# A change to a kernel

A Trainium2 kernel in raw Bass. Each change is traced through the code before it is run; then its result is given, and at the end why.

## The inputs

From the reference program:

~~~python
kernel_name = 'mk_xattn_seq_d2_seqx_r4_1b2e32'
~~~

The reference program's inputs, by name, type and shape:

~~~text
x: float32 [16, 128, 512]
ctx_2048: float32 [16, 128, 512]
mask_BxS2_ik0: int32 [16, 128]
mask_Bx1xSxS2_ff0: float32 [16, 1, 128, 128]
L0_xattn_q_w: float32 [512, 512]
L0_xattn_q_b: float32 [512]
L0_xattn_kv_w: float32 [512, 1024]
L0_xattn_kv_b: float32 [1024]
L0_xattn_out_w: float32 [512, 512]
L0_xattn_out_b: float32 [512]
L0_xattn_postnorm_w: float32 [512]
L0_xattn_mlp_w1: float32 [512, 2048]
L0_xattn_mlp_b1: float32 [2048]
L0_xattn_mlp_w2: float32 [2048, 512]
L0_xattn_mlp_b2: float32 [512]
L1_xattn_Wq: float32 [512, 512]
L1_xattn_bq: float32 [512]
L1_xattn_Wk: float32 [512, 128]
L1_xattn_bk: float32 [128]
L1_xattn_Wv: float32 [512, 128]
L1_xattn_bv: float32 [128]
L1_xattn_Wo: float32 [512, 512]
L1_xattn_bo: float32 [512]
L1_xattn_gamma: float32 [512]
L1_xattn_beta: float32 [512]
~~~

## The kernel

This version passes the check below. Parts that the changes do not touch are left out, as marked.

~~~python
from contextlib import ExitStack
import concourse.bass as bass
from concourse import mybir
F32 = mybir.dt.float32
F32R = mybir.dt.float32r
I32 = mybir.dt.int32
ALU = mybir.AluOpType
ACT = mybir.ActivationFunctionType
AX = mybir.AxisListType
B, R, H = 16, 128, 512
P = 128
KC = H // P
# ... lines 13 to 18 left out
NEWTON = 3
# ... lines 20 to 26 left out
class Walk:
    def __init__(self, per_step):
        self.per_step, self.n, self.it, self.steps = per_step, dict.fromkeys(per_step, 0), None, 0
    def enter(self, it, steps):
        self.it, self.steps, self.entered = it, steps, dict(self.n)
    def leave(self, iterations):
# ... lines 33 to 36 left out
        self.it = None
    def so_far(self, name, slots=1, slot=0):
        before = (self.n[name] - slot + slots - 1) // slots
        if self.it is not None:
            assert self.per_step[name] * self.steps % slots == 0
            before = before + self.it * (self.per_step[name] * self.steps // slots)
# ... lines 43 to 45 left out
        before = self.so_far(name, slots, slot)
        self.n[name] += 1
        return slot, before
    def event(self, name):
        return self.use(name)[1] + 1
def by_chunk(weight):
    return weight.rearrange("(k p) n -> p k n", p=P)
class Staging:
# ... lines 54 to 73 left out
    def load(self, sp, u):
        before = self.sharing(u)[:-1]
        if before:
            sp.wait_ge(self.split, self.splits(before[-1] + 1))
        for parts, cols, frm in self.units[u][1]:
            to = self.view(u)[parts]
            sp.dma_start(to if cols is None else to[:, :, cols], frm).then_inc(self.loaded[self.slot(u)], 16)
    def prefetched(self, n):
        return range(self.first[n], self.first[n] + self.SLOTS)
    def take_hi(self, nc, act, u, targets):
        act.wait_ge(self.loaded[self.slot(u)], self.loads(u))
        for view, (hi, _) in targets:
# ... lines 86 to 100 left out
def xattn_kernel(nc, x, ctx_rows, key_mask, add_mask, q_w0, q_b0, kv_w0, kv_b0, out_w0, out_b0, post_w0,
                 w1, b1, w2, b2, Wq, bq, Wk, bk, Wv, bv, Wo, bo, gamma, beta, out):
    with ExitStack() as top:
        ident = top.enter_context(nc.sbuf_tensor("ident", [P, P], F32))
        between = top.enter_context(nc.sbuf_tensor("between", [P, KC, B * R], F32))
        S = [top.enter_context(nc.psum_tensor(f"S{j}", [P, 512], F32)) for j in range(SB)]
        J = [top.enter_context(nc.psum_tensor(f"J{j}", [P, 512], F32)) for j in range(2)]
        O = top.enter_context(nc.psum_tensor("O", [P, 512], F32))
        T = top.enter_context(nc.psum_tensor("T", [P, 512], F32))
# ... lines 110 to 131 left out
def attention(nc, top, staging, L, ident, between, banks, x, ctx_rows, mask, q_b, kv_b, o_b,
              norm_w, norm_b, out):
    S, J, O, T = banks
    st = ExitStack()
    def sb(name, shape, dt=F32):
        return st.enter_context(nc.sbuf_tensor(f"{name}_{L}", shape, dt))
    def sem(name):
        return top.enter_context(nc.semaphore(f"{name}_{L}"))
# ... lines 140 to 143 left out
    with st:
# ... lines 145 to 167 left out
            V = [sb(f"V{i}", [P, 2, H]) for i in range(2)]
            mrow = [sb(f"mrow{i}", [P, R], I32) for i in range(2)]
            madd = [sb(f"madd{i}", [P, keys]) for i in range(2)]
        else:
            Kn = sb("Kn", [P, KW])
            KT = [[sb(f"KT{i}{h}", [P, 2, R], F32R) for h in HALVES] for i in range(2)]
            V = [sb(f"V{i}", [P, SB, 2, 32]) for i in range(2)]
            madd = [sb(f"madd{i}", [P, R]) for i in range(2)]
        pr = [sb(f"pr{i}", [P, SB, 512]) for i in range(2)]
        nmax = [sb(f"nmax{i}", [P, SB * per_bank]) for i in range(2)]
        den = [sb(f"den{i}", [P, SB * per_bank]) for i in range(2)]
        rec = [sb(f"rec{i}", [P, SB * per_bank]) for i in range(2)]
        pT = sb("pT", [P, SB, 512])
        aT = [[sb(f"aT{i}{h}", [P, KC, R], F32R) for h in HALVES] for i in range(1 + L)]
        res = sb("res", [P, H])
# ... lines 183 to 188 stand in the diff
        mask_loaded = [sem(f"mask_loaded{i}") for i in range(2)]
        stored = [sem(f"stored{i}") for i in range(2)]
        J_full = [sem(f"J_full{i}") for i in range(2)]
        J_taken = [sem(f"J_taken{i}") for i in range(2)]
# ... lines 193 to 208 stand in the diff
            ks = slice(2 * u, 2 * u + 2)
            targets[u0 + u] = [(whole, [w_[:, ks, :] for w_ in wq])]
            targets[staging.first[2 * L + 1] - 2 + u] = [(whole, [w_[:, ks, :] for w_ in wo])]
        if L == 0:
            def take(n):
                return lambda staged: staged.rearrange("p k (f two) -> p k f two", two=2)[:, :, :, n]
            for k in range(KC):
                targets[u0 + 2 + k] = [(take(n), [w_[:, k:k + 1, :] for w_ in ww]) for n, ww in enumerate((wk, wv))]
        else:
            targets[u0 + 2] = [(whole, [w_[:, :, :] for w_ in wkv])]
        end = staging.first[2 * L + 1]
        WEIGHTS = dict(query=range(u0, u0 + 2), key=range(u0 + 2, end - 2), out=range(end - 2, end))
        def prologue(do):
            do["residual"](0, 0)
            for kind in range(2):
                do["turn"](0, 0, kind)
                do["turn_low"](0, 0, kind)
# ... lines 226 to 235 left out
                for c in range(2, KC):
                    do["key"](0, 0, c)
            else:
                do["turn_key"](0, 0)
                do["weights"](WEIGHTS["out"])
            do["projected"](0, 0)
            for pair in range(2):
                do["scores"](0, 0, 0, pair)
                do["mask"](0, 0, 0, pair)
            if L == 0:
                for kind in range(2):
                    do["value"](0, 0, kind)
            for j in range(SB):
                do["exp"](0, 0, 0, j)
            for kind in range(2):
# ... lines 251 to 257 stand in the diff
                    do["exp"](b, s, 0, j)
            exp(0)
            exp(1)
            if L == 0 and behind:
                do["probs"](b - 1, o, 1)
            if ahead:
                do["query"](b + 1, o)
            if L == 1 and behind:
                do["probs"](b - 1, o, 1)
            if L == 0:
                exp(2)
# ... lines 269 to 274 stand in the diff
            do["scores"](b, s, 1, 0)
            do["mask"](b, s, 1, 0)
            if L == 0 and ahead:
                do["turn_query"](b + 1, o)
                do["key"](b + 1, o, 0)
            if behind:
                do["values"](b - 1, o, 1)
            do["normalise"](b, s, 0, 1)
            if ahead:
                do["key"](b + 1, o, 1 - L)
            do["scores"](b, s, 1, 1)
            do["mask"](b, s, 1, 1)
            if L == 0 and ahead:
                do["key"](b + 1, o, 2)
                do["key"](b + 1, o, 3)
        def second_round(do, b, s, ahead, turned, behind):
            o = 1 - s
            do["exp"](b, s, 1, 0)
            if L == 0:
                if behind:
                    do["output"](b - 1, o)
                do["exp"](b, s, 1, 1)
                do["probs"](b, s, 0)
                do["exp"](b, s, 1, 2)
                do["normalise"](b, s, 1, 0)
                do["exp"](b, s, 1, 3)
                if behind:
                    do["norm"](b - 1, o)
                if ahead:
                    do["value"](b + 1, o, 0)
                do["normalise"](b, s, 1, 1)
                if behind and ahead:
                    do["residual"](b + 1, o)
                if ahead:
                    do["projected"](b + 1, o)
                    do["scores"](b + 1, o, 0, 0)
                    do["mask"](b + 1, o, 0, 0)
                    do["value"](b + 1, o, 1)
                if turned:
                    do["turn"](b + 2, s, 0)
                if ahead:
                    do["scores"](b + 1, o, 0, 1)
                if turned:
                    do["turn_low"](b + 2, s, 0)
                    do["turn"](b + 2, s, 1)
                if ahead:
                    do["mask"](b + 1, o, 0, 1)
                if turned:
                    do["turn_low"](b + 2, s, 1)
                do["values"](b, s, 0)
                if behind:
                    do["finish"](b - 1, o)
            else:
                if ahead:
                    do["turn_key"](b + 1, o)
                if behind:
                    do["output"](b - 1, o)
                do["exp"](b, s, 1, 1)
                if turned:
                    do["turn"](b + 2, s, 0)
                do["probs"](b, s, 0)
                if turned:
                    do["turn"](b + 2, s, 1)
                do["exp"](b, s, 1, 2)
                do["normalise"](b, s, 1, 0)
                if turned:
                    do["turn_low"](b + 2, s, 0)
                    do["turn_low"](b + 2, s, 1)
# ... lines 343 to 348 stand in the diff
                    do["mask"](b + 1, o, 0, 0)
                do["normalise"](b, s, 1, 1)
                do["values"](b, s, 0)
# ... lines 352 to 382 stand in the diff
        with nc.Block() as block:
            @block.sync
            def _(sp):
                def load_rows(b, s):
                    sp.dma_start(rows[s][:, 0, :], ctx_rows[b]).then_inc(rows_loaded[s], 16)
                    if L == 0:
                        sp.dma_start(rows[s][:, 1, :], x[b]).then_inc(rows_loaded[s], 16)
                    else:
                        for a in range(2):
                            sp.dma_start(rows[s][:, 1, a * 256:(a + 1) * 256],
                                         between[:, 2 * s + a, bass.ds((b - s) * R, 256)])\
                                .then_inc(rows_loaded[s], 16)
                def load_mask(b, s):
                    if L == 0:
                        sp.dma_start(mrow[s][:, :], mask[b].partition_broadcast(P)).then_inc(mask_loaded[s], 16)
                    else:
                        sp.dma_start(madd[s][:, :], mask[b, 0]).then_inc(mask_loaded[s], 16)
                def load_next(b, s):
# ... lines 401 to 403 left out
                    sp.wait_ge(resid_ready, entries)
                    sp.wait_ge(hT_hi, halves)
                    load_rows(b + 2, s)
                    if L == 0:
                        sp.wait_ge(madd_ready, b + 1)
# ... lines 409 to 411 left out
                def store(b, s):
                    if L == 1:
                        sp.wait_ge(fin_ready, b + 1)
                        sp.dma_start(out[b], fin[s][:, :]).then_inc(stored[s], 16)
                if L == 1:
                    for s in range(2):
                        sp.nop().then_inc(stored[s], 16)
# ... lines 419 to 433 left out
                for to, frm in vectors:
                    sp.dma_start(to, frm.partition_broadcast(P)).then_inc(consts_loaded, 16)
# ... lines 436 to 444 left out
                with sp.Fori(0, (B - 4) // 2) as it:
                    for s in range(2):
                        load_next(it * 2 + s + 2, s)
                        store(it * 2 + s, s)
                for b in range(B - 4, B):
                    store(b, b % 2)
                if L == 1:
                    for s in range(2):
                        sp.wait_ge(stored[s], 16 * (B // 2 + 1))
            @block.gpsimd
            def _(pool):
                if L == 0:
                    pool.memset(ident[:, :], 0.0).then_inc(zeroed, 1)
                    for s in range(2):
                        pool.memset(madd[s][:, R:2 * R], 0.0).then_inc(zeroed, 1)
                    pool.wait_ge(zeroed, 3)
                    pool.affine_select(out=ident[:, :], in_=ident[:, :], compare_op=ALU.not_equal,
                                       fill=1.0, base=0, pattern=[[-1, P]], channel_multiplier=1)\
                        .then_inc(prepared, 1)
# ... lines 464 to 469 stand in the diff
                    pool.nop().then_inc(scaled, 1)
                def normalise(b, s, r, pair):
                    slot = r % 2
                    pool.wait_ge(rec_ready, w.event("pair"))
                    for j in (2 * pair, 2 * pair + 1):
                        part = pr[slot][:, j, :].rearrange("p (h k) -> p h k", k=keys)
                        by = rec[slot][:, j * per_bank:(j + 1) * per_bank]
                        pool.tensor_tensor(part, part, by.unsqueeze(2).broadcast_to([P, per_bank, keys]),
                                           ALU.mult).then_inc(normed, 1)
# ... lines 479 to 488 stand in the diff
                        pool.wait_ge(nrm_ready, b + 1)
                        pool.wait_ge(stored[s], (n + 1) * 16)
                        pool.tensor_tensor(fin[s][:, :], nrm[:, :], nw_all[:, :], ALU.mult).then_inc(scaled, 1)
                        pool.wait_ge(scaled, b + 2)
                        pool.tensor_tensor(fin[s][:, :], fin[s][:, :], nb_all[:, :], ALU.add)\
# ... lines 494 to 500 stand in the diff
                                          projected=other, turn_low=other, moments=other))
            @block.scalar
            def _(act):
                w = Walk(PER_STEP)
                def weights(us):
                    for u in us:
                        staging.take_hi(nc, act, u, targets[u])
                def turn(b, s, kind):
                    j, n = w.use("J", 2)
                    act.wait_ge(J_full[j], n + 1)
                    nc.scalar.activation(hT[0][:, :, kind, :], J[j][:, :].rearrange("p (k r) -> p k r", k=KC),
                                         ACT.Copy).then_inc(hT_hi, 1)
                def query(b, s):
                    w.use("J")
                def key(b, s, c):
                    j, n = w.use("J", 2)
                    if L == 0:
# ... lines 518 to 520 left out
                        nc.scalar.activation(KT[s][0][:, c, :], J[j][:, 0:keys], ACT.Identity,
                                             bias=bk_part[:, c, 0:1]).then_inc(k_hi, 1)
                def value(b, s, kind):
                    w.use("J")
                def turn_query(b, s):
                    _, n = w.use("T")
                    act.wait_ge(T_full, n + 1)
                    nc.scalar.activation(QT[s][0][:, :, :], T[:, :].rearrange("p (k r) -> p k r", k=KC),
                                         ACT.Copy, scale=scale).then_inc(q_hi, 1)
                def turn_key(b, s):
# ... lines 531 to 536 left out
                    last.then_inc(k_hi, 1)
# ... lines 538 to 541 left out
                def exp(b, s, r, j):
# ... lines 543 to 551 left out
                    last.then_inc(p_ready, 1)
                def probs(b, s, r):
                    _, n = w.use("S")
# ... lines 555 to 557 left out
                def output(b, s):
                    j, n = w.use("J", 2)
                    if L == 0:
                        act.wait_ge(J_taken[j], n + 1)
                        nc.scalar.activation(nrm[:, :], res[:, :], ACT.Square, accum_out=stat[:, 0:1])\
                            .then_inc(squared, 1)
                def finish(b, s):
                    if L == 0:
                        _, n = w.use("T")
                        act.wait_ge(T_full, n + 1)
                        nc.scalar.activation(between[:, :, bass.ds(b * R, R)],
                                             T[:, :].rearrange("p (k r) -> p k r", k=KC),
                                             ACT.Copy).then_inc(T_taken, 1)
                def other(*_):
                    pass
                all_entries(act, w, dict(weights=weights, weights_ready=other, turn=turn, query=query, key=key, value=value,
# ... lines 574 to 580 stand in the diff
                if L == 1:
                    halves = ident[:, :].rearrange("p (m a d) -> p a m d", a=2, d=DH1)
                    for a in range(2):
                        last = nc.vector.tensor_reduce(parity[:, a:a + 1], halves[:, a], AX.XY, ALU.add)
                        last.then_inc(zeroed, 1)
                def weights(us):
                    for u in us:
                        staging.take_lo(nc, dve, u, targets[u])
                low = {}
                def turn(b, s, kind):
                    low[kind] = w.use("J", 2)
                def turn_low(b, s, kind):
                    if L == 0 and kind == 0:
                        _, n = w.use("entry", 2)
                        dve.wait_ge(mask_loaded[s], (n + 1) * 16)
                        nc.vector.tensor_scalar(madd[s][:, 0:R], mrow[s][:, :], 0.0, NEG, ALU.is_equal,
                                                ALU.mult).then_inc(madd_ready, 1)
                    j, n = low[kind]
                    dve.wait_ge(J_full[j], n + 1)
                    dve.wait_ge(hT_hi, w.event("hT"))
# ... lines 601 to 603 left out
                def query(b, s):
                    j, n = w.use("J", 2)
                    if isinstance(b, int) and b == 0:
                        dve.wait_ge(consts_loaded, CONSTS)
                        dve.wait_ge(prepared, PREPARED)
                    dve.wait_ge(J_full[j], n + 1)
                    if L == 0:
                        nc.vector.tensor_tensor(Qn[:, :], J[j][:, :], bq_all[:, :], ALU.add)\
                            .then_inc(J_taken[j], 1)
                    else:
                        def by_group(t):
                            return t[:, :].rearrange("p (g c d) -> p g c d", c=GROUPS1, d=DH1)
                        nc.vector.tensor_tensor(Qn[:, :].rearrange("p (c g d) -> p g c d", c=GROUPS1, d=DH1),
                                                by_group(J[j]), by_group(bq_all), ALU.add)\
                            .then_inc(J_taken[j], 1)
                def key(b, s, c):
                    j, n = w.use("J", 2)
                    if L == 1:
                        dve.wait_ge(J_full[j], n + 1)
                        nc.vector.tensor_tensor(Kn[:, :], J[j][:, 0:KW], bkv_all[:, 0:KW], ALU.add)
                        for a in range(2):
                            def heads(t):
                                return t[:, KW:2 * KW].rearrange("p (m a d) -> p a m d", a=2, d=DH1)[:, a]
                            last = nc.vector.tensor_tensor(V[s][:, :, a, a * DH1:(a + 1) * DH1],
                                                           heads(J[j]), heads(bkv_all), ALU.add)
                        last.then_inc(J_taken[j], 1)
                    else:
                        dve.wait_ge(J_full[j], n + 1)
                        dve.wait_ge(k_hi, w.event("k"))
                        nc.vector.scalar_tensor_tensor(KT[s][1][:, c, :], J[j][:, 0:keys], bk_part[:, c, 0:1],
                                                       KT[s][0][:, c, :].bitcast(F32), ALU.add, ALU.subtract)\
                            .then_inc(J_taken[j], 1)
                def value(b, s, kind):
                    j, n = w.use("J", 2)
                    dve.wait_ge(J_full[j], n + 1)
                    nc.vector.tensor_tensor(V[s][:, kind, :], J[j][:, :],
                                            bkv_all[:, :].rearrange("p (f two) -> p f two", two=2)[:, :, 1],
                                            ALU.add).then_inc(J_taken[j], 1)
                def turn_query(b, s):
                    _, n = w.use("T")
                    dve.wait_ge(T_full, n + 1)
                    dve.wait_ge(q_hi, w.event("q"))
                    nc.vector.scalar_tensor_tensor(QT[s][1][:, :, :], T[:, :].rearrange("p (k r) -> p k r", k=KC),
                                                   scale, QT[s][0][:, :, :].bitcast(F32), ALU.mult, ALU.subtract)\
                        .then_inc(T_taken, 1)
                def turn_key(b, s):
                    j, n = w.use("J", 2)
                    dve.wait_ge(J_full[j], n + 1)
                    dve.wait_ge(k_hi, w.event("k"))
                    for a in range(2):
                        last = nc.vector.scalar_tensor_tensor(
                            KT[s][1][:, a, :], J[j][:, 0:R], parity[:, a:a + 1],
                            KT[s][0][:, a, :].bitcast(F32), ALU.mult, ALU.subtract)
                    last.then_inc(J_taken[j], 1)
                scored = {}
                def scores(b, s, r, pair):
                    if pair == 0:
                        _, scored[r] = w.use("S")
                def mask(b, s, r, pair):
                    slot, n = r % 2, scored[r]
                    if r == 0 and pair == 0:
                        if L == 0:
                            dve.wait_ge(madd_ready, b + 1)
                        else:
                            _, m = w.use("entry", 2)
                            dve.wait_ge(mask_loaded[s], (m + 1) * 16)
                        dve.nop().then_inc(bank_seen, 1)
                    for j in (2 * pair, 2 * pair + 1):
                        dve.wait_ge(S_full[j], n + 1)
                        dve.nop().then_inc(bank_seen, 1)
                        for h in range(per_bank):
                            cols = slice(h * keys, (h + 1) * keys)
                            last = nc.vector.tensor_tensor_reduce(
                                pr[slot][:, j, cols], S[j][:, cols], madd[s][:, :], -1.0, FAR, ALU.add,
                                ALU.min, nmax[slot][:, j * per_bank + h:j * per_bank + h + 1])
                        last.then_inc(S_taken[j], 1)
                def normalise(b, s, r, pair):
                    slot = r % 2
                    sums = slice(pair * 2 * per_bank, (pair + 1) * 2 * per_bank)
                    for j in range(2):
                        last = w.event("bank")
                    dve.wait_ge(p_ready, last)
                    nc.vector.reciprocal(rec[slot][:, sums], den[slot][:, sums]).then_inc(rec_ready, 1)
                def probs(b, s, r):
                    _, n = w.use("S")
                    for j in range(0, SB, 2):
                        dve.wait_ge(S_full[j], n + 1)
                        nc.vector.tensor_copy(pT[:, j, :], S[j][:, :]).then_inc(S_taken[j], 1)
                def values(b, s, r):
                    hi, lo = (t[:, RC * r:RC * (r + 1), :] for t in aT[s if L else 0])
                    result = O[:, 0:RC * R].rearrange("p (c r) -> p c r", c=RC)
                    _, n = w.use("O")
                    dve.wait_ge(O_full, n + 1)
                    nc.vector.tensor_copy(hi, result).then_inc(aT_hi, 1)
                    dve.wait_ge(aT_hi, w.event("aT"))
                    nc.vector.tensor_tensor(lo, result, hi.bitcast(F32), ALU.subtract).then_inc(O_taken, 1)
                added = []
                def output(b, s):
                    j, n = w.use("J", 2)
                    added[:] = [(J_taken[j], n + 1)]
                    dve.wait_ge(resid_ready, b + 1)
# ... lines 705 to 719 stand in the diff
                        nc.vector.scalar_tensor_tensor(y, t, 1.5, y, ALU.add, ALU.mult).then_inc(small, 1)
                        dve.wait_ge(small, w.event("small"))
# ... lines 722 to 729 stand in the diff
                        nc.vector.scalar_tensor_tensor(var, var_e, H * EPS, var_o, ALU.add, ALU.add)
                        nc.vector.tensor_tensor(gap, mean_e, mean_o, ALU.subtract).then_inc(small, 1)
                        dve.wait_ge(small, w.event("small"))
                        nc.vector.tensor_scalar(stat[:, 0:1], stat[:, 0:1], 0.5, None, ALU.mult)
                        nc.vector.scalar_tensor_tensor(stat[:, 13:14], gap, 0.25, gap, ALU.mult, ALU.mult)\
                            .then_inc(small, 1)
# ... lines 736 to 741 stand in the diff
                        dve.wait_ge(squared, done)
# ... lines 743 to 754 stand in the diff
                def finish(b, s):
                    if L == 0:
                        w.use("T")
                def other(*_):
                    pass
                all_entries(dve, w, dict(weights=weights, weights_ready=other, turn=turn, query=query, key=key, value=value,
# ... lines 761 to 767 stand in the diff
                if L == 0:
                    pe.wait_ge(prepared, PREPARED)
                def weights_ready(us):
                    pe.wait_ge(staging.split, staging.splits(us[-1] + 1))
                def turn(b, s, kind):
                    if kind == 0:
                        _, e = w.use("entry", 2)
                        pe.wait_ge(rows_loaded[s], (e + 1) * (16 * ROW_LOADS))
                    j, n = w.use("J", 2)
                    pe.wait_ge(J_taken[j], n)
                    for k in range(KC):
                        mm = nc.tensor.transpose(J[j][:, k * R:(k + 1) * R], rows[s][:, kind, k * P:(k + 1) * P],
                                                 ident[:, :])
                    mm.then_inc(J_full[j], 1)
                natural = {}
# ... lines 783 to 806 left out
                def turn_query(b, s):
                    pe.wait_ge(*natural["query"])
                    _, n = w.use("T")
                    natural["turned"] = (T_taken, n + 1)
# ... lines 811 to 820 left out
                def projected(b, s):
                    for name in ("turned", 0, 1):
                        pe.wait_ge(*natural[name])
                scored = {}
                def scores(b, s, r, pair):
                    if pair == 0:
                        _, scored[r] = w.use("S")
# ... lines 828 to 841 left out
                turned = {}
                def probs(b, s, r):
                    slot = r % 2
                    _, n = w.use("S")
                    turned[r] = n
                    for j in range(SB):
                        pe.wait_ge(normed, w.event("bank"))
                        pe.wait_ge(S_taken[j], n)
                        for q in range(4):
                            to = q if L == 0 else (q % 2) * 2 + q // 2
                            mm = nc.tensor.transpose(S[j][:, to * P:(to + 1) * P],
                                                     pr[slot][:, j, q * P:(q + 1) * P], ident[:, :])
                        mm.then_inc(S_full[j], 1)
                def values(b, s, r):
                    _, n = w.use("O")
                    pe.wait_ge(O_taken, n)
                    for j in range(SB):
                        pe.wait_ge(S_taken[j], turned[r] + 1)
# ... lines 860 to 875 left out
                def output(b, s):
                    pe.wait_ge(O_taken, w.event("done") * ROUNDS)
                    j, n = w.use("J", 2)
                    pe.wait_ge(J_taken[j], n)
                    split_product(nc, J[j][:, :], lambda h, k: aT[s if L else 0][h][:, k, :], lambda h, k: wo[h][:, k, :], KC)\
                        .then_inc(J_full[j], 1)
                def finish(b, s):
                    if L == 0:
                        _, n = w.use("T")
                        pe.wait_ge(T_taken, n)
                        pe.wait_ge(nrm_ready, w.so_far("done"))
                        for k in range(KC):
                            mm = nc.tensor.transpose(T[:, k * R:(k + 1) * R], nrm[:, k * P:(k + 1) * P], ident[:, :])
                        mm.then_inc(T_full, 1)
                def other(*_):
                    pass
                all_entries(pe, w, dict(weights=other, weights_ready=weights_ready, turn=turn, query=query, key=key, value=value,
# ... lines 893 to 899 stand in the diff
    RING = 4
    st = ExitStack()
    def sb(name, shape, dt=F32):
        return st.enter_context(nc.sbuf_tensor(f"{name}_m", shape, dt))
    def sem(name):
        return top.enter_context(nc.semaphore(f"{name}_m"))
    with st:
        up = [sb(f"up{h}", [P, KC, FF], F32R) for h in HALVES]
        down = [sb(f"down{h}", [P, FC, H], F32R) for h in HALVES]
        b1_part = sb("b1_part", [P, FC, 1])
        b2_all = sb("b2_all", [P, H])
        nT = [[sb(f"nT{i}{h}", [P, KC, PR], F32R) for h in HALVES] for i in range(2)]
        g = [sb(f"g{i}", [P, PR]) for i in range(RING)]
        gs = [[sb(f"g{i}{h}", [P, PR], F32R) for h in HALVES] for i in range(RING)]
        resid = [sb(f"resid{t}", [P, H]) for t in range(2)]
# ... lines 915 to 920 left out
        resid_ready = [sem(f"resid_ready{t}") for t in range(2)]
        n_hi, n_split, g_hi, g_split = map(sem, ("n_hi", "n_split", "g_hi", "g_split"))
        PER_PAIR = dict(J=FC, g=FC, pair=1, n=1)
# ... lines 924 to 929 left out
        def all_pairs(eng, w, prepare, pair):
            prepare(0, 0)
            pair(0, 0, True, True)
            with eng.Fori(0, (PAIRS - 2) // 2) as it:
                w.enter(it, 2)
                pair(it * 2 + 1, 1, True, False)
                pair(it * 2 + 2, 0, True, False)
                w.leave((PAIRS - 2) // 2)
            pair(PAIRS - 1, 1, False, False)
        with nc.Block() as block:
            @block.sync
            def _(sp):
# ... lines 942 to 954 left out
                with sp.Fori(0, (PAIRS - 2) // 2) as it:
                    load_residual(it * 2 + 1, 1, it + 2)
                    load_residual(it * 2 + 2, 0, it + 2)
# ... lines 958 to 961 left out
            def _(pool):
                pool.wait_ge(consts_loaded, 32)
                with pool.Fori(0, PAIRS) as i:
                    for t in range(2):
                        pool.wait_ge(resid_loaded[t], i * 16 + 16)
                        pool.tensor_tensor(resid[t][:, :], resid[t][:, :], b2_all[:, :], ALU.add)\
                            .then_inc(resid_ready[t], 1)
            @block.scalar
            def _(act):
# ... lines 971 to 974 left out
                def pair(i, t, ahead, first):
# ... lines 976 to 979 left out
                    for f in range(FC):
# ... lines 981 to 989 left out
                        if ahead and f == FC // 2:
# ... lines 991 to 993 left out
            def _(dve):
                w = Walk(PER_PAIR)
                for bank in range(SB):
                    dve.nop().then_inc(A_taken[bank], 1)
                def prepare(i, t):
                    dve.wait_ge(n_hi, w.event("n"))
                    nc.vector.tensor_tensor(nT[t][1][:, :, :], between[:, :, bass.ds(i * PR, PR)],
                                            nT[t][0][:, :, :].bitcast(F32), ALU.subtract).then_inc(n_split, 1)
                def pair(i, t, ahead, first):
# ... lines 1003 to 1005 left out
                    for f in range(FC):
# ... lines 1007 to 1009 left out
                        dve.wait_ge(g_hi, w.event("g"))
                        nc.vector.tensor_tensor(gs[slot][1][:, :], g[slot][:, :], gs[slot][0][:, :].bitcast(F32),
                                                ALU.subtract).then_inc(g_split, 1)
                        if ahead and f == FC // 2:
                            prepare(i + 1, 1 - t)
                    _, n = w.use("pair", 2)
                    for r in range(2):
                        bank = 2 * t + r
                        dve.wait_ge(resid_ready[r], i + 1)
                        dve.wait_ge(A_full[bank], n + 1)
                        nc.vector.tensor_tensor(between[:, 2 * r:2 * r + 2, bass.ds(i * PR, PR)],
                                                S[bank][:, :].rearrange("p (a c) -> p a c", a=2),
                                                resid[r][:, :].rearrange("p (a c) -> p a c", a=2), ALU.add)\
# ... lines 1023 to 1025 left out
            def _(pe):
# ... lines 1027 to 1029 left out
                def pair(i, t, ahead, first):
                    _, m = w.use("pair", 2)
# ... lines 1032 to 1041 left out
                    for f in range(FC):
                        if f + LAG < FC:
                            up_product(f + LAG)
                        pe.wait_ge(g_split, w.event("g"))
# ... lines 1046 to 1062 left out
_OUTS = [((B, R, H), "float32")]
# ... lines 1064 to 1080 left out
~~~

## The check

Each version is built for the chip and then run in the instruction-level simulator with its race detector on. The run must end, and the outputs must be finite and agree with the reference within bounds. A version can fail by a data race, a semaphore race, a deadlock, NaN or inf, wrong values, a read of memory that it has not written, or a refusal by the build. The simulator fills memory that was never written with NaN and refuses most reads of bytes that still belong to an earlier tile.

## Change 1, to the kernel above

~~~diff
--- before.py
+++ after.py
@@ -183,6 +183,8 @@
         nrm = sb("nrm", [P, H])
         stat = sb("stat", [P, 16])
         if L == 1:
+            three_halves = sb("three_halves", [P, 1])
+        if L == 1:
             fin = [sb(f"fin{i}", [P, H]) for i in range(2)]
         consts_loaded, zeroed, prepared = map(sem, ("consts_loaded", "zeroed", "prepared"))
         rows_loaded = [sem(f"rows_loaded{i}") for i in range(2)]
@@ -193,16 +195,18 @@
         S_full = [sem(f"S_full{i}") for i in range(SB)]
         S_taken = [sem(f"S_taken{i}") for i in range(SB)]
         O_full, O_taken, T_full, T_taken = map(sem, ("O_full", "O_taken", "T_full", "T_taken"))
-        (resid_ready, madd_ready, hT_hi, bank_seen, p_ready, rec_ready, normed, aT_hi, q_hi, k_hi, squared,
-         small, nrm_ready, scaled, fin_ready) = map(
+        (resid_ready, madd_ready, hT_hi, bank_seen, p_ready, rec_ready, normed, aT_hi, q_hi, k_hi, summed, squared,
+         small, guess_ready, newton, root_ready, nrm_ready, scaled, fin_ready) = map(
             sem, ("resid_ready", "madd_ready", "hT_hi", "bank_seen", "p_ready", "rec_ready", "normed",
-                  "aT_hi", "q_hi", "k_hi", "squared", "small", "nrm_ready", "scaled", "fin_ready"))
+                  "aT_hi", "q_hi", "k_hi", "summed", "squared", "small", "guess_ready", "newton",
+                  "root_ready", "nrm_ready", "scaled", "fin_ready"))
         PER_STEP = dict(J=10 if L == 0 else 6, S=2 * ROUNDS, O=ROUNDS, T=2 - L, entry=1, hT=2,
                         pair=2 * ROUNDS, bank=SB * ROUNDS, q=1, k=1 if L else KC, aT=ROUNDS, done=1, normed=1,
-                        small=(1 if L == 0 else 4) + 2 + 2 * NEWTON)
+                        newton=4 * NEWTON,
+                        small=1 + 1 + 2 * NEWTON if L == 0 else 3 + 1)
         ROW_LOADS = 2 if L == 0 else 3
         CONSTS = 16 * (5 if L == 0 else 6)
-        PREPARED = 1 if L == 0 else 2
+        PREPARED = 1 if L == 0 else 3
         u0 = staging.first[2 * L]
         targets = {}
         for u in range(2):
@@ -251,7 +255,7 @@
                 do["turn"](1, 1, kind)
                 do["turn_low"](1, 1, kind)
             do["residual"](1, 1)
-        def first_round(do, b, s, ahead, behind):
+        def first_round(do, b, s, ahead, behind, unfinished):
             o = 1 - s
             def exp(j):
                 if behind:
@@ -269,6 +273,9 @@
             do["normalise"](b, s, 0, 0)
             if L == 1 and ahead:
                 do["turn_query"](b + 1, o)
+            if L == 1 and unfinished:
+                do["norm"](b - 2, s)
+                do["affine"](b - 2, s)
             if L == 1:
                 exp(2)
             exp(3)
@@ -343,6 +350,9 @@
                 do["exp"](b, s, 1, 3)
                 if behind:
                     do["moments"](b - 1, o)
+                    do["root"](b - 1, o)
+                    if ahead:
+                        do["residual"](b + 1, o)
                 if ahead:
                     do["projected"](b + 1, o)
                     do["scores"](b + 1, o, 0, 0)
@@ -352,31 +362,31 @@
                 if ahead:
                     do["scores"](b + 1, o, 0, 1)
                     do["mask"](b + 1, o, 0, 1)
-                if behind:
-                    do["norm"](b - 1, o)
-                    do["affine"](b - 1, o)
-                    if ahead:
-                        do["residual"](b + 1, o)
-        def entry(do, b, s, ahead=True, turned=True, behind=True):
-            first_round(do, b, s, ahead, behind)
-            second_round(do, b, s, ahead, turned, behind)
+        def entry(do, b, s, ahead=True, turned=True, unfinished=True):
+            first_round(do, b, s, ahead, True, unfinished)
+            second_round(do, b, s, ahead, turned, True)
         def all_entries(eng, w, do):
             prologue(do)
-            first_round(do, 0, 0, ahead=True, behind=False)
+            first_round(do, 0, 0, ahead=True, behind=False, unfinished=False)
             do["weights_ready"](WEIGHTS["out"])
             second_round(do, 0, 0, ahead=True, turned=True, behind=False)
+            entry(do, 1, 1, unfinished=False)
             with eng.Fori(0, (B - 4) // 2) as it:
                 w.enter(it, 2)
-                entry(do, it * 2 + 1, 1)
                 entry(do, it * 2 + 2, 0)
+                entry(do, it * 2 + 3, 1)
                 w.leave((B - 4) // 2)
-            entry(do, B - 3, 1)
             entry(do, B - 2, 0, turned=False)
             entry(do, B - 1, 1, ahead=False, turned=False)
+            if L == 1:
+                do["norm"](B - 2, 0)
+                do["affine"](B - 2, 0)
             do["probs"](B - 1, 1, 1)
             do["values"](B - 1, 1, 1)
             do["output"](B - 1, 1)
-            do["moments"](B - 1, 1)
+            if L == 1:
+                do["moments"](B - 1, 1)
+                do["root"](B - 1, 1)
             do["norm"](B - 1, 1)
             do["affine"](B - 1, 1)
             do["finish"](B - 1, 1)
@@ -464,6 +474,8 @@
                 else:
                     for s in range(2):
                         pool.memset(V[s][:, :, :, :], 0.0).then_inc(prepared, 1)
+                    pool.memset(three_halves[:, :], 1.5).then_inc(prepared, 1)
+                    pool.wait_ge(prepared, PREPARED)
                 pool.wait_ge(consts_loaded, CONSTS)
                 w = Walk(PER_STEP)
                 if L == 1:
@@ -479,10 +491,19 @@
                 def residual(b, s):
                     _, n = w.use("entry", 2)
                     if not isinstance(b, int) or b >= 2:
-                        pool.wait_ge(nrm_ready, b - 1)
+                        pool.wait_ge(summed if L else nrm_ready, b - 1)
                     pool.wait_ge(rows_loaded[s], (n + 1) * (16 * ROW_LOADS))
                     pool.tensor_tensor(resid[s][:, :], rows[s][:, 1, :], bo_all[:, :], ALU.add)\
                         .then_inc(resid_ready, 1)
+                def root(b, s):
+                    y, t, h = (stat[:, c:c + 1] for c in (2, 3, 10))
+                    pool.wait_ge(guess_ready, b + 1)
+                    for _ in range(NEWTON):
+                        for to, in0, in1, op in ((t, y, y, ALU.mult), (t, t, h, ALU.mult),
+                                                 (t, t, three_halves[:, :], ALU.add), (y, y, t, ALU.mult)):
+                            pool.tensor_tensor(to, in0, in1, op).then_inc(newton, 1)
+                            pool.wait_ge(newton, w.event("newton"))
+                    pool.nop().then_inc(root_ready, 1)
                 def affine(b, s):
                     if L == 1:
                         _, n = w.use("done", 2)
@@ -494,7 +515,7 @@
                             .then_inc(fin_ready, 1)
                 def other(*_):
                     pass
-                all_entries(pool, w, dict(normalise=normalise, residual=residual, norm=other, affine=affine, turn=other,
+                all_entries(pool, w, dict(normalise=normalise, residual=residual, norm=other, root=root, affine=affine, turn=other,
                                           weights=other, weights_ready=other, query=other, key=other, turn_query=other,
                                           turn_key=other, value=other, scores=other, exp=other, probs=other,
                                           values=other, output=other, finish=other, mask=other,
@@ -574,7 +595,7 @@
                                          turn_query=turn_query, turn_key=turn_key, scores=scores, exp=exp,
                                          probs=probs, output=output, finish=finish, normalise=other,
                                          values=other, norm=other, residual=other, mask=other, projected=other,
-                                         turn_low=other, affine=other, moments=other))
+                                         turn_low=other, affine=other, root=other, moments=other))
             @block.vector
             def _(dve):
                 w = Walk(PER_STEP)
@@ -705,15 +726,16 @@
                     dve.wait_ge(J_full[j], n + 1)
                     nc.vector.tensor_tensor(res[:, :], J[j][:, :], resid[s][:, :], ALU.add)\
                         .then_inc(J_taken[j], 1)
-                def inverse_root():
+                def guess():
                     m, y, t, h = (stat[:, c:c + 1] for c in (1, 2, 3, 10))
                     nc.vector.tensor_scalar(h, m, -0.5, None, ALU.mult)
                     nc.vector.tensor_scalar(t.bitcast(I32), m.bitcast(I32), 1, None, ALU.logical_shift_right)\
                         .then_inc(small, 1)
                     dve.wait_ge(small, w.event("small"))
                     nc.vector.tensor_scalar(y.bitcast(I32), t.bitcast(I32), -1.0, float(0x5F3759DF), ALU.mult,
-                                            ALU.add).then_inc(small, 1)
-                    dve.wait_ge(small, w.event("small"))
+                                            ALU.add).then_inc(guess_ready, 1)
+                def newton_steps():
+                    y, t, h = (stat[:, c:c + 1] for c in (2, 3, 10))
                     for _ in range(NEWTON):
                         nc.vector.scalar_tensor_tensor(t, y, h, y, ALU.mult, ALU.mult).then_inc(small, 1)
                         dve.wait_ge(small, w.event("small"))
@@ -722,8 +744,8 @@
                 def moments(b, s):
                     if L == 1:
                         dve.wait_ge(*added[0])
-                        nc.vector.bn_stats(stat[:, 4:10], res[:, :]).then_inc(small, 1)
-                        dve.wait_ge(small, w.event("small"))
+                        nc.vector.bn_stats(stat[:, 4:10], res[:, :]).then_inc(summed, 1)
+                        dve.wait_ge(summed, b + 1)
                         mean_e, var_e, mean_o, var_o, gap, var = (
                             stat[:, c:c + 1] for c in (5, 6, 8, 9, 11, 12))
                         nc.vector.tensor_tensor(stat[:, 0:1], mean_e, mean_o, ALU.add)
@@ -736,6 +758,8 @@
                         dve.wait_ge(small, w.event("small"))
                         nc.vector.scalar_tensor_tensor(stat[:, 1:2], var, 1.0 / H, stat[:, 13:14], ALU.mult,
                                                        ALU.add).then_inc(small, 1)
+                        dve.wait_ge(small, w.event("small"))
+                        guess()
                 def norm(b, s):
                     done = w.event("normed")
                     if L == 0:
@@ -743,12 +767,13 @@
                         nc.vector.tensor_scalar(stat[:, 1:2], stat[:, 0:1], 1.0 / H, EPS, ALU.mult, ALU.add)\
                             .then_inc(small, 1)
                         dve.wait_ge(small, w.event("small"))
-                        inverse_root()
+                        guess()
+                        dve.wait_ge(guess_ready, done)
+                        newton_steps()
                         nc.vector.scalar_tensor_tensor(nrm[:, :], res[:, :], stat[:, 2:3], nw_all[:, :],
                                                        ALU.mult, ALU.mult).then_inc(nrm_ready, 1)
                     else:
-                        dve.wait_ge(small, w.event("small"))
-                        inverse_root()
+                        dve.wait_ge(root_ready, done)
                         dve.wait_ge(scaled, done)
                         nc.vector.tensor_scalar(nrm[:, :], res[:, :], stat[:, 0:1], stat[:, 2:3],
                                                 ALU.subtract, ALU.mult).then_inc(nrm_ready, 1)
@@ -761,7 +786,7 @@
                                          turn_query=turn_query, turn_key=turn_key, scores=scores,
                                          normalise=normalise, probs=probs, values=values, output=output,
                                          norm=norm, finish=finish, exp=other, residual=other, mask=mask,
-                                         projected=other, turn_low=turn_low, affine=other, moments=moments))
+                                         projected=other, turn_low=turn_low, affine=other, root=other, moments=moments))
             @block.tensor
             def _(pe):
                 w = Walk(PER_STEP)
@@ -893,7 +918,7 @@
                                         turn_query=turn_query, turn_key=turn_key, scores=scores,
                                         probs=probs, values=values, output=output, finish=finish,
                                         normalise=other, exp=other, norm=other, residual=other,
-                                        mask=other, projected=projected, turn_low=other, affine=other, moments=other))
+                                        mask=other, projected=projected, turn_low=other, affine=other, root=other, moments=other))
 def mlp(nc, top, staging, between, S, J, x, b1, b2):
     PAIRS, PR = B // 2, 2 * R
     LAG = 2
~~~

### Trace

1. The hunks, in order.
 - Buffers: `three_halves`, [P, 1] F32, in layer 1 only.
 - Semaphores: `summed`, `guess_ready`, `newton`, `root_ready` per layer. `PER_STEP` gets `newton=4 * NEWTON` and a new `small`. Layer 1 `PREPARED` goes from 2 to 3.
 - `first_round`: new `unfinished`; layer 1 runs `norm(b - 2)` and `affine(b - 2)` there.
 - `second_round`, layer 1: `root(b - 1)` and `residual(b + 1)` follow `moments(b - 1)`; the late norm/affine/residual block goes.
 - `all_entries`: entry 1 is peeled, the loop covers entries 2 to 13, and a tail is added.
 - Pool: memset of `three_halves`, a wait, `residual` gated by `summed`, new `root`.
 - Vector: `inverse_root` is split into `guess` and `newton_steps`; `bn_stats` increments `summed`; `norm` waits `root_ready`.
 - Dispatch tables get `root`.

2. New operand. `pool.memset(three_halves[:, :], 1.5).then_inc(prepared, 1)` precedes `pool.wait_ge(prepared, PREPARED)`. Two V memsets plus this one give 3, equal to the new constant. The vector wait in `query` for b = 0 uses the same constant and is met. In layer 0 the only increment is the one from `affine_select`, and `PREPARED` stays 1. All `root` operands are fp32 SBUF columns, so the Pool engine touches no PSUM. The buffer grows by 4 bytes per partition.

3. Loop bounds. Entry 0 is unrolled, entry 1 is peeled, the loop has (16 - 4) // 2 = 6 trips: trip 0 runs entries 2 and 3, trip 3 runs 8 and 9, trip 5 runs 12 and 13. Entries 14 and 15 follow. `turn(b + 2)` reaches 15 at entry 13, and entry 14 has `turned=False`. Slots: entry 2 passes s = 0, entry 3 passes s = 1, correct parity. J counts per step (10 or 6) are even, so peeling one entry leaves the bank parity unchanged. For `residual`, three uses of `entry` precede the loop; trip 0 entry 2 does residual(3) with index 3, slot 1, before = 1, threshold 2 loads: correct.

4. Does `small` balance? Layer 0: one in `norm`, one shift in `guess`, six Newton increments: 8 = 1 + 1 + 6. Layer 1: gap, squared gap, variance, shift: 4 = 3 + 1. Each increment has one `w.event("small")` wait, including the new one before `guess()`. `bn_stats` is out of this count and waits `summed` at `b + 1`. In layer 1 entry 1 uses 4 before the loop and each trip uses 8, as `Walk` computes. The body of `leave` is partly left out; the usages of one step agree with `PER_STEP`, and names an engine never uses existed before too (the scalar engine never uses `entry`).

5. `newton`: root makes 3 × 4 = 12 increments, each followed by a wait on `w.event("newton")`. root(0) at entry 1 ends at 12; trip 0 ends at 36; the per-step figure is 12. The arithmetic is t = y·y, t·h with h = -m/2, +1.5, y·t: the same Newton step. The `pool.nop().then_inc(root_ready, 1)` deserves suspicion, since the Trainium skill's PSUM page says a nop's increment does not mean earlier engine work is complete. Here the preceding `pool.wait_ge(newton, ...)` waits for the last multiply's own completion, so the nop is truthful.

6. Is column 10 (h) visible to the Pool engine at `guess_ready`? The h write carries no increment. The shift after it is waited on through `small`, and only then is the y write issued, whose completion raises `guess_ready`. The skill's PSUM page calls the vector queue strict FIFO, and by the time the shift has completed h, ahead of it, has gone through the same pipe. y and t are likewise complete: t by `small`, y by the increment itself.

7. Can vector overwrite `stat` while `root` runs? Take b = 0: moments(0) and guess at entry 1, root(0) on Pool. The next `stat` writer is moments(1) in entry 2's second round. Before it, in entry 2's first round, norm(0) executes `dve.wait_ge(root_ready, done)` with done = 1. So the overwrite follows root(0). Middle: norm(6) at entry 8 waits 7, and moments(7) comes later in that entry. Last: entry 15 does norm(13) then moments(14); the tail does norm(14), output(15), moments(15), root(15), norm(15). In the other direction, root(b)'s write to y waits `guess_ready`, which lies behind norm(b - 1)'s read on the vector queue. No overlap.

8. Is `res` still the right entry at the delayed norm? output(b - 1) fills it in entry b's second round; norm(b - 1) reads it in entry b + 1's first round; output(b) overwrites it in the second round of b + 1. In the tail norm(14) precedes output(15). Each value is read before replacement, by the same engine in order.

9. `residual` gate. Entry b calls residual(b + 1), which waits `summed >= b`. moments(b - 1) raises it to b, after `dve.wait_ge(*added[0])` on the J_taken increment of output(b - 1), the last reader of resid[o]. Entry 1: residual(2) waits 1, supplied by moments(0). residual(0) and (1) in the prologue skip the wait. In layer 0 the gate is still `nrm_ready`.

10. `nrm` and `fin`. norm(b) waits `scaled >= b + 1`: one nop plus b multiplies, so affine(b - 1) has read nrm. affine(b) waits `nrm_ready >= b + 1`. Its `done` index is 0 entering the loop since entry 1 is not unfinished: affine(0) wants stored[0] >= 16 (the nop), affine(2) at entry 4 wants 32 (store(0)). After six trips the count is 12, slot 0, matching affine(12, 0) at entry 14.

11. Deadlock through the later store? The sync queue runs load_next(2), store(0), load_next(3), store(1), and so on, so load_next(b) stands behind store(b - 3). store(b - 3) needs affine(b - 3), at entry b - 1's first round; load_next(b) feeds turn(b + 2) in entry b's second round. That is ahead of need. affine(b) needs store(b - 2), which stands behind load_next(b); the printed gates there are residual(b), made at entry b - 1, and the hT halves. The lines 409 to 411, with the layer 1 mask gate, are left out; layer 1's mask buffer is last read in entry b's first round, before affine(b) at entry b + 2. After the loop store(12) to store(15) match the tail affines.

12. Deadlock between Pool and vector? Pool order in entry b: normalise(1,0), root(b - 1), residual(b + 1), normalise(1,1). Vector order: normalise(1,0), moments(b - 1) with guess, then masks, normalise(1,1). First round: vector norm(b - 2) needs root(b - 2), queued on Pool in the previous entry. Each wait points to earlier work.

13. Layer 0 after the split: `norm` calls `guess()`, waits `guess_ready >= done`, then `newton_steps()`. The removed wait after y is replaced by that one. `root` is called only under layer 1 branches, and all five tables have the key.

14. The riskiest access is Pool's in-place update of `stat` columns 2 and 3 against vector's next guess; `dve.wait_ge(root_ready, done)` closes it. No fault was found in counts, order, or operands; the remaining doubt is the unseen mask gate on the sync queue and `leave`. The forecast is a pass.

Verdict before the run: it passes the check (chance of passing: 90 in 100).

### Result

The version passed the check.

## Why change 1 passed

A near version failed with a data race:

~~~text
RaceCondition: Single-core race (core 0)
WRITE(res_1) without proper synchronization with prior op READ(res_1) which is DVE instruction #2845, but this WRITE is only synchronized with DVE instructions through #2844.
[cut]
~~~

From that version to this one (the hunks that bear on the fault; 13 others are left out):

~~~diff
--- before.py
+++ after.py
@@ -270,4 +274,7 @@
             if L == 1 and ahead:
                 do["turn_query"](b + 1, o)
+            if L == 1 and unfinished:
+                do["norm"](b - 2, s)
+                do["affine"](b - 2, s)
             if L == 1:
                 exp(2)
@@ -281,7 +288,4 @@
                 do["values"](b - 1, o, 1)
             do["normalise"](b, s, 0, 1)
-            if L == 1 and unfinished:
-                do["norm"](b - 2, s)
-                do["affine"](b - 2, s)
             if ahead:
                 do["key"](b + 1, o, 1 - L)
@@ -747,10 +768,11 @@
                             .then_inc(small, 1)
                         dve.wait_ge(small, w.event("small"))
-                        inverse_root()
+                        guess()
+                        dve.wait_ge(guess_ready, done)
+                        newton_steps()
                         nc.vector.scalar_tensor_tensor(nrm[:, :], res[:, :], stat[:, 2:3], nw_all[:, :],
                                                        ALU.mult, ALU.mult).then_inc(nrm_ready, 1)
                     else:
-                        dve.wait_ge(small, w.event("small"))
-                        inverse_root()
+                        dve.wait_ge(root_ready, done)
                         dve.wait_ge(scaled, done)
                         nc.vector.tensor_scalar(nrm[:, :], res[:, :], stat[:, 0:1], stat[:, 2:3],
~~~

The weak point is `res` in layer 1. `norm(b - 2)` reads it in its last instruction, and `output(b - 1)` overwrites it in the same entry, both on the vector engine.

The near version ran `norm` after `do["values"](b - 1, o, 1)` and `do["normalise"](b, s, 0, 1)`. The message says the write was ordered only through #2844, while the read is #2845. Likely #2844 is the last Newton step of `inverse_root()`, whose completion is waited on through `small`, and #2845 is the `tensor_scalar` that fills `nrm`. The entry is not printed. Likely it is B - 1, where `ahead=False` drops `key` and `turn_key`, so no printed vector wait before the write covers that read.

The passing version puts `norm` before `values`. There `nc.vector.tensor_copy(hi, result).then_inc(aT_hi, 1)` comes after the read, and `dve.wait_ge(aT_hi, w.event("aT"))` waits for that copy, hence for everything ahead of it, before `output` writes. `O_taken` gives a second path through `pe.wait_ge(O_taken, w.event("done") * ROUNDS)`. The tail has the same order: `norm(B - 2)`, `values`, `output`. In the kernel before the change, `values` of the next entry also stood between `norm` and the next `output`.

The deciding rule, from the message, is that issue order on the vector engine is not enough; a wait or an explicit drain must cover the earlier instruction's completion.

On a chip. No chip run of this version is shown, and a pass in the simulator leaves that open.

The trace in hindsight. The forecast was right, but the decisive risk was closed by a wrong reason. Step 8 asked the right question about `res` and closed with "by the same engine in order". That is false as a reason: the near version also has the same engine and the same program order, and it raced. The true closing line is the `aT_hi` wait in `values`, which the step does not name. Step 14 accordingly ranks the `stat` update as riskiest.

The counts recomputed in steps 3, 4, 5, 9 and 10 hold. Step 11 leans on left-out gate lines, and steps 4 and 10 on `leave`; the pass settles those doubts for the simulator. Step 13 miscounts: the diff adds `root` to four dispatch tables (Pool, scalar, vector and tensor), not five, since the sync block does not call `all_entries`; the slip does not change the verdict.

To carry over. When a read at the end of one block is moved relative to a later overwrite on the same vector queue, find a semaphore wait between them that covers the read's completion, and recheck the last entry, where the `ahead` blocks and their waits are gone.
